# Cross-attention with rotary positions, then a ternary-weight feed-forward block

A Trainium2 kernel in Tile, and a series of changes to it. Each change is traced through the code, then its result is given.

The kernel works on B = 4 batches with S = D = 512, C = 256 and F = 2048. A prologue builds rotary tables and the first queries and keys; then a burst loop walks 32 groups of four heads, eight units each, in which PE forms `logits` some units ahead, DVE takes `maxima`, ScalarE takes exponentials and PE weighs the values. Queries, keys, attended rows and weight signs pass through DRAM tiles on the SP queue, and side work (projections, sums and signs of weight chunks) is queued as chores or put off to a later burst with `put_off`. A manual schedule fixes the order on the named engines, while Tile's slots and tracked accesses order everything else. After the bursts `attn` closes and a second ordered section runs the feed-forward layers, with the last batch's projection in its first steps.

## The inputs

The reference program's inputs, by name, type and shape:

~~~text
x: float32 [4, 512, 512]
ctx_1024: float32 [4, 512, 256]
fside_BxSx2_0: float32 [4, 512, 2]
L0_xattn_Wq: float32 [512, 512]
L0_xattn_Wkv: float32 [256, 1024]
L0_xattn_Wout: float32 [512, 512]
L0_xattn_bout: float32 [512]
L0_ffn_w_fc: float32 [2048, 512]
L0_ffn_w_proj: float32 [512, 2048]
~~~

## The kernel

This version passes the check below.

~~~python
import math
from contextlib import ExitStack
import concourse.bass as bass
import concourse.tile as tile
from concourse import mybir
from concourse._compat import with_exitstack
from concourse.masks import make_identity
F32 = mybir.dt.float32
F32R = mybir.dt.float32r
AF = mybir.ActivationFunctionType
ALU = mybir.AluOpType
AX = mybir.AxisListType
P = 128
HD = 16
HP = 32
KS = 4 * HD
HG = 4
EPS_LN = 1e-5
EPS = 1e-6
Q_B = 128.0
ROPE_BASE = 10000.0
TWO_PI_HI = 6.28125
TWO_PI_LO = 2.0 * math.pi - 6.28125
ROUND = 1.5 * 2.0**23
SIN_MAX = 3.1415925
@with_exitstack
def xattn_ffn(
    ctx: ExitStack,
    tc: tile.TileContext,
    x: bass.AP,
    ctxT: bass.AP,
    pos: bass.AP,
    wq: bass.AP,
    wkv: bass.AP,
    wout: bass.AP,
    bout: bass.AP,
    wfcT: bass.AP,
    wprojT: bass.AP,
    out: bass.AP,
):
    nc = tc.nc
    B, S, D = x.shape
    C = ctxT.shape[1]
    F = wfcT.shape[1]
    NT = S // P
    NTT = B * NT
    KD, KC, KF = D // P, C // P, F // P
    NH = D // HD
    NG = NH // HG
    NS = 4
    NU = NT * HG // 2
    LEAD = 12
    FIRST = 10
    NES = 4
    VS = HD + 1
    FB = F // 512
    XH = 3
    RATE, RATE_END = 1.3, 1.1
    UB = 5
    PSUM = bass.MemoryType.PSUM
    const = ctx.enter_context(tc.tile_pool(name="const", bufs=1))
    big = ctx.enter_context(tc.tile_pool(name="big", bufs=1))
    small = ctx.enter_context(tc.tile_pool(name="small", bufs=4))
    dram = ctx.enter_context(tc.tile_pool(name="dram", bufs=1, space=bass.MemoryType.DRAM))
    x_sb = big.tile([P, NTT, D], F32, name="x_sb")
    wq_sb = big.tile([P, KD, D], F32, name="wq_sb", tag="w0")
    wkv_sb = big.tile([P, KC, 2 * D], F32, name="wkv_sb", tag="w1")
    wout_sb = big.tile([P, KD, D], F32, name="wout_sb")
    bout_sb = const.tile([P, D], F32, name="bout_sb")
    wfc_d = dram.tile([D, F], F32, name="wfc_d")
    wproj_d = dram.tile([F, D], F32, name="wproj_d")
    q_st, k_st = {}, {}
    q_d = [dram.tile([4 * D, S], F32, name=f"q_d{b}") for b in range(B)]
    k_d = [dram.tile([4 * D, S], F32, name=f"k_d{b}") for b in range(B)]
    av_d = [dram.tile([NG * P, S], F32, name=f"av_d{b}") for b in range(B)]
    rden_d = [dram.tile([NH, S], F32, name=f"rden_d{b}") for b in range(B)]
    trig_d = dram.tile([2, 2, HD // 2, B * S], F32, name="trig_d")
    attn = ExitStack()
    apool = attn.enter_context(tc.tile_pool(name="apool", bufs=2))
    ps_s = attn.enter_context(tc.tile_pool(name="ps_s", bufs=3, space=PSUM))
    ps_v = attn.enter_context(tc.tile_pool(name="ps_v", bufs=1, space=PSUM))
    ps_t = attn.enter_context(tc.tile_pool(name="ps_t", bufs=1, space=PSUM))
    ordered = {
        mybir.EngineType.PE,
        mybir.EngineType.DVE,
        mybir.EngineType.Activation,
        mybir.EngineType.SP,
        mybir.EngineType.Pool,
    }
    order = tc.manual_schedule(engines=ordered)
    order.__enter__()
    def load_x(b, t0=0, n=NT):
        nc.sync.dma_start(
            x_sb[:, b * NT + t0 : b * NT + t0 + n, :],
            x[b, t0 * P : (t0 + n) * P, :].rearrange("(t p) d -> p t d", p=P),
        )
    ctx_tiles = {}
    def load_ctx(b):
        ctx_tiles[b] = apool.tile([P, KC, S], F32, name=f"c_sb{b}", tag="c_sb", bufs=1)
        nc.sync.dma_start(ctx_tiles[b], ctxT[b].rearrange("(k p) s -> p k s", p=P))
    def load_columns(dst, w, c0, c1):
        nc.sync.dma_start(dst[:, :, c0:c1], w[:, c0:c1].rearrange("(k p) n -> p k n", p=P))
    TW = B * S // HD * 2
    trig_sb = apool.tile([P, 4, TW], F32, name="trig_sb", tag="es", bufs=NES)
    pos_sb = trig_sb[:, 0, :]
    load_x(0, 0, 1)
    for n in range(2):
        nc.scalar.dma_start(
            pos_sb[n * P // 2 : (n + 1) * P // 2, :],
            pos.rearrange("a (c w) -> a c w", w=TW)
            .unsqueeze(0)
            .to_broadcast([4, 2, B * S // TW, TW]),
        )
    for t in range(1, NT):
        load_x(0, t, 1)
    ctx_tiles[0] = apool.tile([P, KC, S], F32, name="c_sb0", tag="c_sb", bufs=1)
    nc.scalar.dma_start(ctx_tiles[0], ctxT[0].rearrange("(k p) s -> p k s", p=P))
    load_columns(wkv_sb, wkv, 0, P)
    load_columns(wq_sb, wq, 0, P)
    ident = const.tile([P, P], F32, name="ident")
    make_identity(nc, ident)
    ones = const.tile([P, P], F32, name="ones")
    nc.gpsimd.memset(ones, 1.0)
    mhalf = const.tile([P, NT], F32, name="mhalf")
    nc.gpsimd.memset(mhalf, -0.5)
    row = apool.tile([P, P], F32, name="row", tag="avs", bufs=1)
    r4 = row.rearrange("p (n i c) -> p n i c", n=2, i=4)
    for i in range(4):
        nc.gpsimd.memset(r4[:, :, i, :], ROPE_BASE ** (-i / 4.0))
    col = const.tile([P, 2], F32, name="col")
    nc.gpsimd.memset(col[0 : P // 2, 1:2], math.pi / 2)
    nc.gpsimd.memset(col[P // 2 : P, 1:2], 0.0)
    nc.vector.tensor_tensor(row, row, ident, ALU.mult)
    nc.vector.tensor_reduce(col[:, 0:1], row, AX.X, ALU.add)
    mparts = []
    for i in range(2):
        mp = apool.tile([P, NT, P], F32, name=f"mparts{i}", tag=f"mparts{i}", bufs=1)
        nc.gpsimd.memset(mp, 0.0)
        mparts.append(mp)
    sel_col = const.tile([P, 2], F32, name="sel_col")
    sel = const.tile([P, 2, P], F32R, name="sel")
    def make_sel():
        nc.vector.tensor_reduce(
            sel_col,
            ident.rearrange("p (h c) -> p h c", h=2)[:, :, 0:4].rearrange(
                "p h (l r) -> p r h l", r=2
            ),
            AX.XY,
            ALU.add,
        )
        for r in range(2):
            nc.vector.tensor_scalar(sel[:, r, :], ones, sel_col[:, r : r + 1], None, ALU.mult)
    VW = NH * VS + HD
    va = []
    for i in range(2):
        va_i = big.tile([P, NT, VW], F32, name=f"va{i}", tag=f"va{i}")
        nc.gpsimd.memset(va_i, 1.0)
        va.append(va_i)
    def rstd(var, scale, eps, n, name):
        r = small.tile([P, n], F32, name=name, tag=f"rstd{n}")
        nc.gpsimd.tensor_scalar(r, var, scale, eps, ALU.mult, ALU.add)
        nc.gpsimd.tensor_tensor(r, r, mhalf[:, :n], ALU.pow)
        return r
    trig = big.tile([P, 2, 2, S], F32, name="trig", tag="w5")
    def trig_tables():
        ang, turns, sines = (trig_sb[:, n, :] for n in range(1, 4))
        e = nc.vector
        e.tensor_scalar(ang, pos_sb, col[:, 0:1], col[:, 1:2], ALU.mult, ALU.add)
        e.tensor_scalar(turns, ang, 0.5 / math.pi, ROUND, ALU.mult, ALU.add)
        e.tensor_scalar(turns, turns, ROUND, None, ALU.subtract)
        for part in (TWO_PI_HI, TWO_PI_LO):
            e.scalar_tensor_tensor(ang, turns, -part, ang, ALU.mult, ALU.add)
        e.tensor_scalar(ang, ang, SIN_MAX, -SIN_MAX, ALU.min, ALU.max)
        half = P // 2
        nc.scalar.activation(sines, ang, AF.Sin)
        nc.scalar.activation(turns[half:, :], ang[half:, :], AF.Sin, scale=-1.0)
        for n, j, src in ((0, 0, sines), (0, 1, sines), (1, 0, turns), (1, 1, sines)):
            nc.sync.dma_start(
                trig_d[n, j].rearrange("r (c w) -> (r c) w", w=TW),
                src[n * half : (n + 1) * half, :],
            )
    def load_trig(b):
        for n in range(2):
            nc.sync.dma_start(
                trig[:, b % 2, n, :],
                trig_d[n]
                .rearrange("j r t -> (j r) t")[:, b * S : (b + 1) * S]
                .unsqueeze(0)
                .to_broadcast([P // HD, HD, S]),
            )
    later = {}, {}
    def put_off(k, f, end=0):
        later[end].setdefault(k, []).append(f)
    def run(k, end=0):
        for f in later[end].pop(k, []):
            f()
    def bank(name):
        if prologue[0]:
            return ps_s.tile([P, 2, S], F32, name=name, tag="s")[:, 0, :]
        return ps_t.tile([P, S], F32, name=name, tag="t")
    prologue = [True]
    norms = {}
    def norm1(b, t):
        if t == 0:
            norms[b] = [small.tile([P, NT, 2], F32, name=f"mv1_{b}", tag="mv1")]
        mv = norms[b][0]
        st = small.tile([P, 6], F32, name=f"st1_{b}_{t}", tag="st1")
        nc.vector.bn_stats(st, x_sb[:, b * NT + t, :])
        nc.vector.bn_aggr(mv[:, t, :], st)
        if t == NT - 1:
            norms[b].append(rstd(mv[:, :, 1], 1.0, EPS_LN, NT, f"r1_{b}"))
    xh, xT = {}, {}
    def normed(b, t):
        tt = b * NT + t
        mv, r = norms[b]
        xh[b, t] = apool.tile([P, D], F32, name=f"xh{tt}", tag="xh", bufs=XH)
        nc.vector.tensor_scalar(
            xh[b, t], x_sb[:, tt, :], mv[:, t, 0:1], r[:, t : t + 1], ALU.subtract, ALU.mult
        )
    def add_bias(b, t):
        nc.gpsimd.tensor_tensor(
            x_sb[:, b * NT + t, :], x_sb[:, b * NT + t, :], bout_sb, ALU.add
        )
    def product(p, w, x, start, stop):
        for j in range(P // HP):
            nc.tensor.matmul(
                p[j * HP : (j + 1) * HP, :],
                w[:, j * HP : (j + 1) * HP],
                x,
                start=start,
                stop=stop,
            )
    class Chore:
        def __init__(self, name, steps, step, post, cost=1.0, ready=0):
            self.name, self.steps, self.step, self.post = name, steps, step, post
            self.cost, self.ready, self.done = cost, ready, 0
        def go(self):
            if self.done == 0:
                self.p = bank(self.name)
            self.step(self.p, self.done)
            self.done += 1
            return self.done == self.steps
    def tokens(b, t, ready=0):
        def step(tp, _):
            if t == 0:
                xT[b] = big.tile([P, KD, S], F32, name=f"xT{b}", tag="w4")
            for k in range(KD):
                nc.tensor.transpose(
                    tp[:, k * P : (k + 1) * P], xh[b, t][:, k * P : (k + 1) * P], ident
                )
        def post(tp, k):
            put_off(
                k + 1,
                lambda: nc.scalar.copy(
                    xT[b][:, :, t * P : (t + 1) * P], tp.rearrange("p (k n) -> p k n", k=KD)
                ),
            )
            if b > 0 and t + XH < NT:
                put_off(k + 1, lambda: normed(b, t + XH), 1)
        return Chore(f"xtp{b}_{t}", 1, step, post, 0.7, ready)
    stored = set()
    SWAP = [(p // HD) * HD + (p + HD // 2) % HD for p in range(32)]
    def heads(b, n, what):
        name = f"{what}{b}_{n}"
        steps = KD if what == "q" else KC
        def step(p, k):
            src, w = (xT[b], wq_sb) if what == "q" else (ctx_tiles[b], wkv_sb)
            product(p, w[:, k, n * P : (n + 1) * P], src[:, k, :], k == 0, k == steps - 1)
        def post(p, k):
            e = nc.vector if prologue[0] else nc.gpsimd
            rot = apool.tile([P, S], F32, name=f"rot_{name}", tag="rot")
            oth = apool.tile([P, S], F32, name=f"oth_{name}", tag="oth")
            high = apool.tile([P, S], F32R, name=f"sh_{name}", tag="sh")
            low = apool.tile([P, S], F32, name=f"sl_{name}", tag="sl")
            dst = (q_d if what == "q" else k_d)[b][n * 4 * P : (n + 1) * 4 * P, :]
            rows = dst.rearrange("(p k) s -> k p s", k=4)
            def swap():
                nc.vector.stream_shuffle(oth, rot, SWAP)
                e.tensor_tensor(oth, oth, trig[:, b % 2, 1, :], ALU.mult)
                e.tensor_tensor(rot, rot, trig[:, b % 2, 0, :], ALU.mult)
                e.tensor_tensor(rot, rot, oth, ALU.add)
                if not prologue[0]:
                    e.tensor_copy(high, rot)
                    e.tensor_tensor(low, rot, high.bitcast(F32), ALU.subtract)
            def split():
                nc.scalar.copy(high, rot)
                e.tensor_tensor(low, rot, high.bitcast(F32), ALU.subtract)
            def store(part, blocks):
                for i in blocks:
                    nc.sync.dma_start(rows[i], part)
                if part is not high_f:
                    stored.add((b, n, what))
            high_f = high.bitcast(F32)
            hs, ls = ((0, 2), (1, 3)) if what == "q" else ((0, 1), (2, 3))
            put_off(k + 1, lambda: nc.scalar.copy(rot, p))
            put_off(k + 1, swap, 1)
            if prologue[0]:
                put_off(k + 1, split, 1)
            d = 1 if prologue[0] else 4
            put_off(k + d, lambda: store(high_f, hs), 1)
            put_off(k + d + (not prologue[0]), lambda: store(low, ls), 1)
        return Chore(f"{what}p{name}", steps, step, post)
    def values(b, t):
        def step(p, k):
            product(
                p,
                ctx_tiles[b][:, k, t * P : (t + 1) * P],
                wkv_sb[:, k, D : 2 * D],
                k == 0,
                k == KC - 1,
            )
        def post(p, k):
            put_off(
                k + 1,
                lambda: nc.scalar.copy(
                    va[b % 2][:, t, 0 : NH * VS].rearrange("p (h d) -> p h d", d=VS)[:, :, 0:HD],
                    p.rearrange("p (h d) -> p h d", d=HD),
                ),
            )
        return Chore(f"vp{b}_{t}", KC, step, post)
    def load_stacks(i):
        b, g = divmod(i, NG)
        r0 = g * HG * KS
        for n, st, d in (("k", k_st, k_d), ("q", q_st, q_d)):
            st[i] = big.tile([P, 2, S], F32R, name=f"{n}_st{i}", tag=f"{n}_st{i % NS}")
            nc.sync.dma_start(
                st[i].bitcast(F32),
                d[b][r0 : r0 + HG * KS, :].rearrange("(r p) s -> p r s", p=P),
            )
    half_rows = [slice(h * KS, (h + 1) * KS) for h in range(2)]
    mx = {}
    mrows = {}
    def logits(i, u):
        t, r = divmod(u, 2)
        lp = ps_s.tile([P, 2, S], F32, name=f"lp{i}_{u}", tag="s")
        for h, rows in enumerate(half_rows):
            nc.tensor.matmul(
                lp[:, h, :],
                q_st[i][rows, r, t * P : (t + 1) * P],
                k_st[i][rows, r, :],
                start=True,
                stop=True,
            )
        return lp
    def maxima(i, u, lp):
        t, r = divmod(u, 2)
        if u == 0:
            mx[i] = small.tile([P, NT, 2, 2], F32, name=f"mx{i}", tag="mx")
        nc.vector.tensor_reduce(mx[i][:, t, :, r], lp, AX.X, ALU.max, negate=True)
        if u == NU - 1:
            mp = mparts[i % 2].rearrange("p t (h c) -> p t h c", h=2)
            high = mp[:, :, :, 0:2]
            nc.vector.tensor_copy(high.bitcast(F32R), mx[i])
            nc.vector.tensor_tensor(
                mp[:, :, :, 2:4].bitcast(F32R), mx[i], high, ALU.subtract
            )
    def place_maxima(i):
        def step(tp, _):
            for t in range(NT):
                nc.tensor.transpose(tp[:, t * P : (t + 1) * P], mparts[i % 2][:, t, :], ident)
        def post(tp, k):
            mrows[i] = apool.tile([P, S], F32R, name=f"mrows{i}", tag="mrows")
            put_off(k + 1, lambda: nc.scalar.copy(mrows[i], tp))
        return Chore(f"mtp{i}", 1, step, post, 0.7)
    def exponentials(i, u):
        c, r = divmod(u, 2)
        sp = ps_s.tile([P, 2, S], F32, name=f"sp{i}_{u}", tag="s")
        for h, rows in enumerate(half_rows):
            nc.tensor.matmul(
                sp[:, h, :],
                k_st[i][rows, r, c * P : (c + 1) * P],
                q_st[i][rows, r, :],
                start=True,
                stop=False,
            )
        for h, rows in enumerate(half_rows):
            nc.tensor.matmul(
                sp[:, h, :], sel[rows, r, :], mrows[i][rows, :], start=False, stop=True
            )
        es = apool.tile([P, 2, S], F32, name=f"es{i}_{u}", tag="es", bufs=NES)
        nc.scalar.activation(es, sp, AF.Exp, scale=1.0 / math.sqrt(HD))
        return es
    def weigh(i, c, es, av):
        b, g = divmod(i, NG)
        for r in range(2):
            for h in range(2):
                j = 2 * r + h
                v0 = (g * HG + j) * VS
                nc.tensor.matmul(
                    av[j * HP : (j + 1) * HP, :],
                    va[b % 2][:, c, v0 : v0 + HP],
                    es[r][:, h, :],
                    start=c == 0,
                    stop=c == NT - 1,
                )
    aT = {}
    def attended(i, av, k):
        b, g = divmod(i, NG)
        n = g // 2
        avs = apool.tile([P, S], F32, name=f"avs{i}", tag="avs", bufs=1)
        nc.scalar.copy(avs, av)
        nc.sync.dma_start(av_d[b][g * P : (g + 1) * P, :], avs)
        if g == 0:
            aT[b] = big.tile([P, KD, S], F32, name=f"aT{b}", tag="aT", bufs=2)
        if g % 2 == 0:
            return
        rows = av_d[b][n * 2 * P : (n + 1) * 2 * P, :].rearrange("(h r) s -> h r s", r=HP)
        W = 2 * HG * S // P
        den = small.tile([P, W], F32, name=f"den{i}", tag="den", bufs=2)
        rec = rden_d[b][n * 2 * HG : (n + 1) * 2 * HG, :]
        def fetch():
            nc.sync.dma_start(den, rows[:, HD, :].rearrange("h (q w) -> h q w", w=W))
            nc.sync.dma_start(aT[b][:, n, :], rows[:, 0:HD, :])
        def invert():
            nc.vector.reciprocal(den, den)
            nc.sync.dma_start(rec.rearrange("h (q w) -> (h q) w", w=W), den)
        def spread():
            rb = big.tile([P, S], F32, name=f"rb{i}", tag="rb")
            nc.sync.dma_start(rb, rec.unsqueeze(1).to_broadcast([2 * HG, HD, S]))
            nc.gpsimd.tensor_tensor(aT[b][:, n, :], aT[b][:, n, :], rb, ALU.mult)
        put_off(k + 2, fetch, 1)
        put_off(k + 6, invert, 1)
        put_off(k + 7, spread, 1)
    def projected(b, t, ready=0):
        def step(p, k):
            product(
                p,
                aT[b][:, k, t * P : (t + 1) * P],
                wout_sb[:, k, :],
                k == 0,
                k == KD - 1,
            )
        tt = b * NT + t
        def post(p, k):
            put_off(
                k + 1, lambda: nc.vector.tensor_tensor(x_sb[:, tt, :], p, x_sb[:, tt, :], ALU.add)
            )
        return Chore(f"op{b}_{t}", KD, step, post, 1.0, ready)
    NW = F // P
    wsums = const.tile([P, 2 * NW], F32, name="wsums")
    gam_fc = const.tile([P, 3], F32, name="gam_fc")
    gam_pr = const.tile([P, 3], F32, name="gam_pr")
    def chunk(c):
        if c < NW:
            k, n = divmod(c, FB)
            rows, cols = slice(k * P, (k + 1) * P), slice(n * 512, (n + 1) * 512)
            return wfcT[rows, cols], wfc_d[rows, cols], gam_fc
        rows = slice((c - NW) * P, (c - NW + 1) * P)
        return wprojT[rows, :], wproj_d[rows, :], gam_pr
    def sum_chunk(c, k):
        w = apool.tile([P, D], F32, name=f"wm{c}", tag="wch", bufs=4)
        nc.sync.dma_start(w, chunk(c)[0])
        put_off(
            k + 4,
            lambda: nc.vector.tensor_reduce(
                wsums[:, c : c + 1], w, AX.X, ALU.add, apply_absolute_value=True
            ),
            1,
        )
    def sign_chunk(c, k):
        w = apool.tile([P, D], F32, name=f"ws{c}", tag="wch", bufs=4)
        src, dst, gam = chunk(c)
        nc.sync.dma_start(w, src)
        low = apool.tile([P, D], F32, name=f"low{c}", tag="low", bufs=1)
        def signs():
            nc.vector.scalar_tensor_tensor(w, w, gam[:, 1:2], low, ALU.is_gt, ALU.subtract)
        put_off(k + 2, lambda: nc.gpsimd.tensor_scalar(low, w, gam[:, 2:3], None, ALU.is_lt), 1)
        put_off(k + 5, signs, 1)
        put_off(k + 6, lambda: nc.sync.dma_start(dst, w), 1)
    def mean_abs(layer, gam):
        total = small.tile([P, 1], F32, name=f"total{layer}", tag="total")
        nc.vector.tensor_reduce(
            total, wsums[:, layer * NW : (layer + 1) * NW], AX.X, ALU.add
        )
        def step(gp, _):
            nc.tensor.matmul(gp[:, 0:1], ones, total, start=True, stop=True)
        def post(gp, k):
            def f():
                nc.vector.tensor_scalar(gam[:, 0:1], gp[:, 0:1], 1.0 / (F * D), None, ALU.mult)
                nc.vector.tensor_scalar(gam[:, 1:2], gam[:, 0:1], EPS, 0.5, ALU.add, ALU.mult)
                nc.vector.tensor_scalar(gam[:, 2:3], gam[:, 1:2], -1.0, None, ALU.mult)
            put_off(k + 1, f)
        return Chore(f"gp{layer}", 1, step, post, 0.3)
    wproj_sb = {}
    def load_second(i):
        for n in "kq":
            f = len(wproj_sb)
            w = big.tile([P, 2, D], F32R, name=f"wproj{f}", tag=f"{n}_st{i % NS}")
            nc.sync.dma_start(
                w.bitcast(F32),
                wproj_d[f * P : (f + 2) * P, :].rearrange("(k p) n -> p k n", p=P),
            )
            for k in range(2):
                wproj_sb[f + k] = w[:, k, :]
    mv1, f1, dT = {}, {}, {}
    def stats(i):
        st = small.tile([P, 6], F32, name=f"st2_{i}", tag="st2")
        mv1[i] = small.tile([P, 2], F32, name=f"mv2_{i}", tag="mv2")
        nc.vector.bn_stats(st, x_sb[:, i, :])
        nc.vector.bn_aggr(mv1[i], st)
        f1[i] = rstd(mv1[i][:, 1:2], 1.0 + EPS, EPS * EPS_LN, 1, f"r_a{i}")
    def prepare(i, pool, tag, bufs=2):
        d = pool.tile([P, D], F32, name=f"d{i}", tag=tag, bufs=bufs)
        nc.vector.tensor_scalar(
            d, x_sb[:, i, :], mv1[i][:, 0:1], f1[i], ALU.subtract, ALU.mult
        )
        return d
    def first_T(i, d, tp):
        b, t = divmod(i, NT)
        if t == 0:
            dT[b] = (
                big.tile([P, KD, S], F32R, name=f"dTh{b}", tag="aT", bufs=2),
                big.tile([P, KD, S], F32R, name=f"dTl{b}", tag=f"va{b % 2}"),
            )
        for k in range(KD):
            nc.tensor.transpose(tp[:, k, :], d[:, k * P : (k + 1) * P], ident)
        def split():
            high, low = (x[:, :, t * P : (t + 1) * P] for x in dT[b])
            nc.scalar.copy(high, tp)
            nc.vector.tensor_tensor(low, tp, high.bitcast(F32), ALU.subtract)
        return split
    def first_chore(t, ready):
        split = []
        def step(p, _):
            split.append(first_T(t, first_d.pop(t), p.rearrange("p (k n) -> p k n", k=KD)))
        return Chore(f"tp_d{t}", 1, step, lambda p, k: put_off(k + 1, split[0]), 0.7, ready)
    n_groups = B * NG
    n_units = n_groups * NU
    k0 = -1000
    def chore(c):
        nonlocal k0
        while not c.go():
            pass
        c.post(c.p, k0)
        k0 += 1
        run(k0)
        run(k0, 1)
    trig_tables()
    for t in range(NT):
        norm1(0, t)
    load_trig(0)
    load_columns(wkv_sb, wkv, D, 2 * D)
    load_columns(wkv_sb, wkv, P, D)
    load_columns(wq_sb, wq, P, D)
    for t in range(XH):
        normed(0, t)
    prologue[0] = False
    first_keys = heads(0, 0, "k")
    while not first_keys.go():
        pass
    prologue[0] = True
    for t in range(NT):
        chore(tokens(0, t))
        if t + XH < NT:
            normed(0, t + XH)
    first_keys.post(first_keys.p, k0)
    chore(heads(0, 0, "q"))
    load_stacks(0)
    load_stacks(1)
    for what in "kq":
        chore(heads(0, 1, what))
    make_sel()
    load_x(1)
    nc.sync.dma_start(bout_sb, bout.to_broadcast([P, D]))
    prologue[0] = False
    lps = {}
    fill = [values(0, t) for t in range(NT)]
    for n in range(FIRST + 1):
        k0 += 1
        run(k0)
        if n < FIRST:
            lps[n] = logits(*divmod(n, NU))
        if n > 0:
            maxima(*divmod(n - 1, NU), lps.pop(n - 1))
        run(k0, 1)
        if fill:
            if fill[0].go():
                fill[0].post(fill[0].p, k0)
                fill.pop(0)
        if n == NU + 1:
            c = place_maxima(0)
            c.go()
            c.post(c.p, k0)
    assert not fill
    nc.sync.dma_start(wout_sb, wout.rearrange("(k p) n -> p k n", p=P))
    k0 += 1
    for d in later:
        for k in sorted(d):
            d.setdefault(max(k - k0, 0), []).extend(d.pop(k))
    stream = []
    done = FIRST
    for s in range(n_units):
        stream.append(("s", s))
        lead = LEAD + 1 if s < n_units - 3 * NU else LEAD + 3
        for _ in range(2):
            if done < min(s + lead, n_units):
                stream.append(("l", done))
                done += 1
    bursts = [stream[j : j + 3] for j in range(0, len(stream), 3)]
    burst_of = {x: k for k, burst in enumerate(bursts) for x in burst}
    def when(i, u=0):
        return burst_of["s", i * NU + u]
    def prepared(b, ready):
        yield [tokens(b, t, ready) for t in range(NT)] + [
            heads(b, n, w) for n in range(2) for w in "kq"
        ] + [values(b, t) for t in range(NT)]
        yield [heads(b, 2, w) for w in "kq"]
        yield [heads(b, 3, w) for w in "kq"]
    def projections(b):
        return [projected(b, t, when((b + 1) * NG + 2, 4)) for t in range(NT)]
    queue = [heads(0, n, w) for n in (2, 3) for w in "kq"]
    queue += sum(prepared(1, when(2)), [])
    a, c2, c3 = prepared(2, when(NG))
    op = projections(0)
    queue += a + op[:2] + c2 + op[2:] + c3
    a, c2, c3 = prepared(3, when(2 * NG))
    queue += a + projections(1) + c2 + c3
    n_prep = len(queue)
    queue += projections(2)
    queue += [first_chore(t, when(n_groups - 2, 2 * t + 1) + 1) for t in range(NT)]
    n_queue = len(queue)
    loads_behind = {
        f"kpk{b}_3": lambda b=b: (load_ctx(b + 1), load_trig(b + 1)) for b in range(B - 1)
    }
    wanted = []
    urgent = []
    due = []
    av, es, first_d = {}, {}, {}
    open_chore = None
    credit = 0.0
    for k, burst in enumerate(bursts):
        run(k)
        for kind, s in burst:
            i, u = divmod(s, NU)
            if kind == "l":
                lp = logits(i, u)
                maxima(i, u, lp)
                if u == NU - 1:
                    urgent.append((k + 1, place_maxima(i)))
                continue
            b, g = divmod(i, NG)
            if i == 0 and u in (2, 5):
                wanted.append(2 + u // 4)
            if u == 6 and 4 <= i + 3 < n_groups:
                wanted.append(i + 3)
            while wanted and {(wanted[0] // NG, wanted[0] % NG // 2, w) for w in "kq"} <= stored:
                load_stacks(wanted.pop(0))
            if i in (0, 4) and u == 0:
                load_x(2 + i // 4)
            if u % 2 == 0 and (b == 0 and g == 0 or b < 2 and g == 5):
                norm1(b + 1 + (g > 0), u // 2)
            if u % 2 == 0 and u // 2 < XH and (b == 0 and g == 1 or b < 2 and g == 7):
                normed(b + 1 + (g > 1), u // 2)
            if g == 5 and u % 2 == 0:
                add_bias(b, u // 2)
            if u in (2, 6):
                c = 2 * i + u // 4
                if c < 2 * NW:
                    sum_chunk(c, k)
                c -= 18
                if 0 <= c < 2 * NW:
                    sign_chunk(c, k)
            if u == 6 and i in (8, 16):
                urgent.append((k, mean_abs(i // 8 - 1, (gam_fc, gam_pr)[i // 8 - 1])))
            if b == B - 1:
                if g >= NG - NS and u == NU - 1:
                    load_second(i)
                if g == 4 and u == 0:
                    wfc_sb = []
                    for n, tag in enumerate(("w0", "w1", "w4", "w5")):
                        wfc_sb.append(big.tile([P, F], F32R, name=f"wfc{n}", tag=tag))
                        nc.sync.dma_start(wfc_sb[n].bitcast(F32), wfc_d[n * P : (n + 1) * P, :])
                if g == 5 and u < NT:
                    stats(u)
                if g == 6 and u % 2 == 0:
                    first_d[u // 2] = prepare(u // 2, apool, "xh", XH)
            es[u] = exponentials(i, u)
            if u % 2:
                due.append((k + 1, i, u // 2, (es[u - 1], es[u])))
        run(k, 1)
        while due and due[0][0] <= k:
            _, j, c, e = due.pop(0)
            if c == 0:
                av[j] = ps_v.tile([P, S], F32, name=f"av{j}", tag="v")
            weigh(j, c, e, av[j])
            if c == NT - 1:
                put_off(k + 1, lambda j=j, k=k: attended(j, av.pop(j), k + 1))
        credit = min(credit + (RATE if n_queue - len(queue) < n_prep else RATE_END), 3.0)
        used_bank = False
        next_urgent = urgent[0][0] if urgent else 10**6
        g_next = min(
            (burst_of["l", j * NU + NU - 1] + 1
             for j in range(n_groups)
             if ("l", j * NU + NU - 1) in burst_of and burst_of["l", j * NU + NU - 1] + 1 >= k),
            default=10**6,
        )
        next_urgent = min(next_urgent, g_next)
        while True:
            if open_chore is None:
                if urgent and urgent[0][0] <= k:
                    if used_bank:
                        break
                    open_chore = urgent.pop(0)[1]
                    open_chore.urgent = True
                elif queue and queue[0].ready <= k and not used_bank and credit >= queue[0].cost:
                    c = queue[0]
                    if next_urgent <= k or c.steps > 2.2 * (next_urgent - k):
                        break
                    open_chore = queue.pop(0)
                    open_chore.urgent = False
                else:
                    break
            left = open_chore.steps - open_chore.done
            must = open_chore.urgent or next_urgent - k <= 1
            if not must and credit < open_chore.cost:
                break
            credit -= open_chore.cost
            if open_chore.go():
                if open_chore.name in loads_behind:
                    put_off(k + 1, loads_behind[open_chore.name], 1)
                open_chore.post(open_chore.p, k)
                open_chore = None
                used_bank = True
    assert not queue and not urgent and open_chore is None, (len(queue), len(urgent))
    for _, j, c, e in due:
        weigh(j, c, e, av[j])
    left = sorted(later[0].keys() | later[1].keys())
    attended(n_groups - 1, av.pop(n_groups - 1), left[-1])
    for k in left:
        run(k)
        run(k, 1)
    nc.scalar.activation(small.tile([P, 1], F32, name="gelu_1", tag="gelu_1"), ones[:, 0:1], AF.Gelu)
    left = sorted(later[1])
    run(left[0], 1)
    order.__exit__(None, None, None)
    attn.close()
    fpool = ctx.enter_context(tc.tile_pool(name="fpool", bufs=2))
    ps_h = ctx.enter_context(tc.tile_pool(name="ps_h", bufs=2, space=PSUM))
    ps_o = ctx.enter_context(tc.tile_pool(name="ps_o", bufs=1, space=PSUM))
    ps_x = ctx.enter_context(tc.tile_pool(name="ps_x", bufs=1, space=PSUM))
    ps_m = ctx.enter_context(tc.tile_pool(name="ps_m", bufs=1, space=PSUM))
    ones_r = fpool.tile([P, P], F32R, name="ones_r", bufs=1)
    wsum = fpool.tile([P, D], F32, name="wsum", bufs=1)
    hid, parts, acc, fin, outs, opre = {}, {}, {}, {}, {}, {}
    def xbank(name):
        return ps_x.tile([P, KD, P], F32, name=name, tag="x")
    def first(b, f):
        hp = ps_h.tile([P, S], F32, name=f"hp{b}_{f}", tag="h")
        for k in range(KD):
            for half in range(2):
                nc.tensor.matmul(
                    hp,
                    wfc_sb[k][:, f * P : (f + 1) * P],
                    dT[b][half][:, k, :],
                    start=half == 0 and k == 0,
                    stop=half == 1 and k == KD - 1,
                )
        hid[b, f] = fpool.tile([P, S], F32, name=f"h{b}_{f}", tag="h", bufs=3)
        nc.scalar.activation(hid[b, f], hp, AF.Gelu, scale=gam_fc[:, 0:1])
    def split(b, f):
        x = hid.pop((b, f))
        high = fpool.tile([P, S], F32R, name=f"hh{b}_{f}", tag="hh", bufs=UB)
        nc.scalar.copy(high, x)
        low = fpool.tile([P, S], F32R, name=f"hl{b}_{f}", tag="hl", bufs=UB)
        if f == 0:
            acc[b] = [
                fpool.tile([P, S], F32, name=f"acc{n}{b}", tag=f"acc{n}") for n in range(2)
            ]
            nc.scalar.activation(acc[b][1], x, AF.Square)
            nc.vector.tensor_tensor(low, x, high.bitcast(F32), ALU.subtract)
            acc[b].append(x)
        else:
            sq = fpool.tile([P, S], F32, name=f"sq{b}_{f}", tag="sq")
            nc.scalar.activation(sq, x, AF.Square)
            old = acc[b].pop() if f == 1 else acc[b][0]
            nc.vector.tensor_tensor(acc[b][0], old, x, ALU.add)
            nc.vector.tensor_tensor(low, x, high.bitcast(F32), ALU.subtract)
            nc.vector.tensor_tensor(acc[b][1], acc[b][1], sq, ALU.add)
        parts[b, f] = (high, low)
    def second(b, f, t):
        if f == 0 and t == 0:
            outs[b] = [
                ps_o.tile([P, D], F32, name=f"fp{b}_{i}", tag=f"o{i}") for i in range(NT)
            ]
        for half in range(2):
            nc.tensor.matmul(
                outs[b][t],
                parts[b, f][half][:, t * P : (t + 1) * P],
                wproj_sb[f],
                start=half == 0 and f == 0,
                stop=half == 1 and f == KF - 1,
            )
    def column_sums():
        p = ps_m.tile([P, D], F32, name="wsp", tag="m")
        for f in range(KF):
            nc.tensor.matmul(p, ones_r, wproj_sb[f], start=f == 0, stop=f == KF - 1)
        nc.scalar.copy(wsum, p)
    def totals(b):
        p = ps_m.tile([P, 2, NT], F32, name=f"tot{b}", tag="m")
        for n in range(2):
            for t in range(NT):
                nc.tensor.matmul(
                    p[:, n, t : t + 1],
                    acc[b][n][:, t * P : (t + 1) * P],
                    ones[:, 0:1],
                    start=True,
                    stop=True,
                )
        m = small.tile([P, 3, NT], F32, name=f"m{b}", tag="m")
        nc.vector.tensor_scalar(m[:, 0, :], p[:, 0, :], -1.0 / F, None, ALU.mult)
        nc.vector.tensor_scalar(m[:, 1, :], p[:, 1, :], 1.0 / F, None, ALU.mult)
        nc.gpsimd.tensor_tensor(m[:, 2, :], m[:, 0, :], m[:, 0, :], ALU.mult)
        nc.gpsimd.tensor_tensor(m[:, 1, :], m[:, 1, :], m[:, 2, :], ALU.subtract)
        nc.gpsimd.tensor_scalar(m[:, 1, :], m[:, 1, :], 0.0, None, ALU.max)
        r = rstd(m[:, 1, :], 1.0, EPS, NT, f"r_b{b}")
        nc.gpsimd.tensor_tensor(r, r, gam4, ALU.mult)
        fin[b] = (m, r)
    def centered(b, t):
        o = fpool.tile([P, D], F32, name=f"o{b}_{t}", tag="o", bufs=4)
        nc.vector.scalar_tensor_tensor(
            o, wsum, fin[b][0][:, 0, t : t + 1], outs[b][t], ALU.mult, ALU.add
        )
        opre[b, t] = o
    def finish(b, t):
        o = opre.pop((b, t))
        nc.vector.scalar_tensor_tensor(
            o, o, fin[b][1][:, t : t + 1], x_sb[:, b * NT + t, :], ALU.mult, ALU.add
        )
        nc.sync.dma_start(out[b, t * P : (t + 1) * P, :], o)
    ordered = {mybir.EngineType.PE, mybir.EngineType.DVE, mybir.EngineType.Activation}
    with tc.manual_schedule(engines=ordered):
        gam4 = small.tile([P, NT], F32, name="gam4", tag="gam4")
        nc.gpsimd.tensor_scalar(gam4, ones[:, 0:NT], gam_pr[:, 0:1], None, ALU.mult)
        steps = [(b, f) for b in range(B) for f in range(KF)]
        todo = list(steps)
        after = {}
        ds = {}
        hold = 0
        def behind(n, f):
            after.setdefault(n, []).append(f)
        for n, s in enumerate(left[1:]):
            behind(2 + n, lambda s=s: run(s, 1))
        for n in range(len(steps) + 4):
            on = n < len(steps)
            if on:
                b, f = steps[n]
                first(b, f)
                split(b, f)
                if f == KF - 1 and b + 1 < B:
                    behind(n + 1, lambda b=b: totals(b))
            if on and b == 0 and 6 <= f < 6 + NT:
                t = f - 6
                p = xbank(f"op{B - 1}_{t}").rearrange("p k n -> p (k n)")
                for k in range(KD):
                    nc.tensor.matmul(
                        p,
                        aT[B - 1][:, k, t * P : (t + 1) * P],
                        wout_sb[:, k, :],
                        start=k == 0,
                        stop=k == KD - 1,
                    )
                i = (B - 1) * NT + t
                nc.vector.tensor_tensor(x_sb[:, i, :], p, x_sb[:, i, :], ALU.add)
            if on and b + 1 < B:
                at = (10, 11, 13, 14) if b == 0 else (6, 9, 12, 14)
                for t in range(NT):
                    i = (b + 1) * NT + t
                    if f == at[t] - 4:
                        stats(i)
                    elif f == at[t] - 2:
                        ds[i] = prepare(i, fpool, "d")
                    elif f == at[t]:
                        first_T(i, ds.pop(i), xbank(f"tp_d{i}"))()
            if n == 3:
                nc.vector.tensor_copy(ones_r, ones)
            if n == 7:
                column_sums()
            count = 0
            while todo and count < 2 and n >= hold:
                sb, sf = todo[0]
                m = sb * KF + sf
                if on and n - m < 2:
                    break
                if sb == B - 1 and sf >= KF - 2:
                    break
                todo.pop(0)
                count += 1
                for t in range(NT):
                    second(sb, sf, t)
                if sf == KF - 1:
                    hold = n + 3
                    for t in range(NT):
                        behind(n, lambda b=sb, t=t: centered(b, t))
                        behind(n + 1 + t, lambda b=sb, t=t: finish(b, t))
                    break
            for x in after.pop(n, []):
                x()
            if not on and len(todo) == 2:
                break
        for n in sorted(after):
            for x in after[n]:
                x()
        for t in range(NT):
            for sb, sf in todo:
                second(sb, sf, t)
            if t == 0:
                totals(B - 1)
            centered(B - 1, t)
            if t > 0:
                finish(B - 1, t - 1)
        finish(B - 1, NT - 1)
def kernel(
    x,
    ctx_1024,
    fside_BxSx2_0,
    L0_xattn_Wq,
    L0_xattn_Wkv,
    L0_xattn_Wout,
    L0_xattn_bout,
    L0_ffn_w_fc,
    L0_ffn_w_proj,
):
    import numpy as np
    import concourse.bacc as bacc
    from concourse.bass_utils import run_bass_kernel_spmd
    D = np.shape(x)[-1]
    def by_pair(w):
        w = np.asarray(w)
        w = w.reshape(w.shape[0], D // HD, 2, 4, 2).transpose(0, 1, 4, 3, 2)
        return w.reshape(w.shape[0], D)
    wkv = np.asarray(L0_xattn_Wkv)
    arrays = {
        "x": np.asarray(x),
        "ctxT": np.asarray(ctx_1024).transpose(0, 2, 1),
        "pos": np.asarray(fside_BxSx2_0).reshape(-1, 2).T,
        "wq": by_pair(L0_xattn_Wq),
        "wkv": np.concatenate([by_pair(wkv[:, :D]), wkv[:, D:]], axis=1),
        "wout": np.asarray(L0_xattn_Wout),
        "bout": np.asarray(L0_xattn_bout).reshape(1, D),
        "wfcT": np.asarray(L0_ffn_w_fc).T,
        "wprojT": np.asarray(L0_ffn_w_proj).T,
    }
    arrays = {f"in_{k}": np.ascontiguousarray(a) for k, a in arrays.items()}
    nc = bacc.Bacc("TRN2", target_bir_lowering=False, num_devices=1)
    args = [
        nc.dram_tensor(k, a.shape, mybir.dt.from_np(a.dtype), kind="ExternalInput").ap()
        for k, a in arrays.items()
    ]
    args.append(nc.dram_tensor("out", np.shape(x), F32, kind="ExternalOutput").ap())
    with tile.TileContext(nc) as tc:
        xattn_ffn(tc, *args)
    r = run_bass_kernel_spmd(nc, [arrays], core_ids=[0])
    return r.results[0]["out"]
~~~

## The check

Each version is built for the chip and then run in the instruction-level simulator with its race detector on. The run must end, and the outputs must be finite and agree with the reference within bounds. A version can fail by a data race (a PSUM bank conflict among them), a semaphore race, a deadlock, NaN or inf, wrong values, a read of memory that it has not written, or a refusal by the build. The simulator fills memory that was never written with NaN and refuses most reads of bytes that still belong to an earlier tile. Tile gives a tile its slot at its first write; tiles of one tag take their slots in the order in which the code first writes them, while other ready work may be reordered; a deadlock over slots is found when the kernel is built.

## Change 1, to the kernel above

~~~diff
--- before.py
+++ after.py
@@ -50,7 +50,6 @@
     NS = 4
     NU = NT * HG // 2
     LEAD = 12
-    FIRST = 10
     NES = 4
     VS = HD + 1
     FB = F // 512
@@ -85,7 +84,6 @@
         mybir.EngineType.DVE,
         mybir.EngineType.Activation,
         mybir.EngineType.SP,
-        mybir.EngineType.Pool,
     }
     order = tc.manual_schedule(engines=ordered)
     order.__enter__()
@@ -556,28 +554,29 @@
     first_keys.post(first_keys.p, k0)
     chore(heads(0, 0, "q"))
     load_stacks(0)
-    load_stacks(1)
-    for what in "kq":
-        chore(heads(0, 1, what))
     make_sel()
     load_x(1)
     nc.sync.dma_start(bout_sb, bout.to_broadcast([P, D]))
+    for t in range(NT):
+        chore(values(0, t))
     prologue[0] = False
     lps = {}
-    fill = [values(0, t) for t in range(NT)]
-    for n in range(FIRST + 1):
+    fill = [heads(0, 1, "k"), heads(0, 1, "q")]
+    for n in range(LEAD + 2):
         k0 += 1
+        if n == 8:
+            load_stacks(1)
         run(k0)
-        if n < FIRST:
+        if n < LEAD:
             lps[n] = logits(*divmod(n, NU))
-        if n > 0:
+        if n > 0 and n - 1 < LEAD:
             maxima(*divmod(n - 1, NU), lps.pop(n - 1))
         run(k0, 1)
-        if fill:
+        if fill and n < LEAD - 2:
             if fill[0].go():
                 fill[0].post(fill[0].p, k0)
                 fill.pop(0)
-        if n == NU + 1:
+        if n == LEAD:
             c = place_maxima(0)
             c.go()
             c.post(c.p, k0)
@@ -588,14 +587,10 @@
         for k in sorted(d):
             d.setdefault(max(k - k0, 0), []).extend(d.pop(k))
     stream = []
-    done = FIRST
     for s in range(n_units):
         stream.append(("s", s))
-        lead = LEAD + 1 if s < n_units - 3 * NU else LEAD + 3
-        for _ in range(2):
-            if done < min(s + lead, n_units):
-                stream.append(("l", done))
-                done += 1
+        if s + LEAD < n_units:
+            stream.append(("l", s + LEAD))
     bursts = [stream[j : j + 3] for j in range(0, len(stream), 3)]
     burst_of = {x: k for k, burst in enumerate(bursts) for x in burst}
     def when(i, u=0):
~~~

The change drops Pool from the manual order, computes `values(0, t)` before the opening loop and `heads(0, 1, ...)` inside it, and keeps `logits` exactly `LEAD` units ahead. Two things are to be checked: whether each `load_stacks` follows the `heads` stores it reads and precedes the `logits` that use it, and whether unordered `gpsimd` work gets its slots without a cycle against the ordered engines.

`heads(b, n, ...)` writes rows 512n to 512n + 511, which serve groups 2n and 2n + 1. `chore(heads(0, 0, "q"))` codes the last stores before `load_stacks(0)`, and `load_stacks(1)` stands at n = 8, ahead of `logits(1, 0)`. `heads(0, 1, "q")` ends at n = 5, so its low store falls at n = 10; group 2 loads at unit 2 and is first used beside unit 4. Group 4 is wanted at unit 14; `heads(0, 2, "q")` ends in burst 5, stores last in burst 10, the `stored` gate opens at unit 17, and its logits stand beside unit 20. Batch 1's first heads need about 15 credits at 1.3 a burst, with 24 bursts left before group 8 is wanted.

In the bursts `gpsimd` first writes `sh`, `sl`, `low` and the `rstd` tiles. An `sh` or `sl` slot is freed by an earlier chore's SP store, which is coded ahead of the new chore's own stores. `low` is freed by the previous chunk's `signs`, which DVE reaches before the next chunk's `signs`. Tags `rstd4` and `rstd1` each have four slots for the four tiles made by then. Each wait points to an earlier tile, and an unordered Pool instruction that waits holds back its dependents, later tiles of its tag and the slots of the tiles it reads, but not Pool's other ready work.

Verdict: it passes the check.

Result: the version passed the check.

## Change 2, to the kernel above

~~~diff
--- before.py
+++ after.py
@@ -448,7 +448,7 @@
         rows = slice((c - NW) * P, (c - NW + 1) * P)
         return wprojT[rows, :], wproj_d[rows, :], gam_pr
     def sum_chunk(c, k):
-        w = apool.tile([P, D], F32, name=f"wm{c}", tag="wch", bufs=4)
+        w = apool.tile([P, D], F32, name=f"wm{c}", tag="wch", bufs=3)
         nc.sync.dma_start(w, chunk(c)[0])
         put_off(
             k + 4,
@@ -458,7 +458,7 @@
             1,
         )
     def sign_chunk(c, k):
-        w = apool.tile([P, D], F32, name=f"ws{c}", tag="wch", bufs=4)
+        w = apool.tile([P, D], F32, name=f"ws{c}", tag="wch", bufs=3)
         src, dst, gam = chunk(c)
         nc.sync.dma_start(w, src)
         low = apool.tile([P, D], F32, name=f"low{c}", tag="low", bufs=1)
~~~

The change reduces tag `wch`, shared by `sum_chunk` and `sign_chunk`, from four slots to three. Two things are to be checked: whether three slots cover the `wch` tiles alive while `sum_chunk` and `sign_chunk` run in the same bursts, and whether the ordered SP queue can issue the store put off to `k + 6` before any load that needs the slot it frees.

For 18 <= c < 32 one unit loads sum chunk c and sign chunk c - 18, every four units. A sum tile is held to k + 4, a sign tile to k + 6. From unit 2 to unit 232, unit s is stream entry 2s + 2, so units 94, 98 and 102 fall in bursts 63, 66 and 68. At unit 102, sign chunks 5 and 6 hold two slots until their stores in bursts 69 and 72. Sum chunk 25 takes the slot freed by sign chunk 4, and the load of sign chunk 7 finds none.

Both sign stores stand behind that load on the ordered SP queue. Only the `tensor_reduce` of sum chunk 25, on DVE at burst 72, could free a slot. Group 11 ends at unit 95 in burst 64, so `attended` runs at 66 and puts `fetch` at 68 and `invert` at 72. `invert` was put off before the reduce, so `nc.vector.reciprocal(den, den)` precedes it on DVE. That reciprocal needs `den` from `fetch`, which `run(68, 1)` codes behind the stuck load. The load waits for the reduce, the reduce for the reciprocal, the reciprocal for `fetch`, and `fetch` for the load.

Verdict: it deadlocks.

Result: the version deadlocked.

~~~text
DeadlockException: Deadlock detected!
Tile ws7_2810 (needed by I-2811, InstDMACopy from kernel.py::463) is waiting for a slot of tag 'wch' of pool 'apool' (bufs=3); all of that tag's slots are held by wm25_2808, ws5_2639, ws6_2730.
Tile sp13_7_3038 (needed by I-3039, InstMatmult from kernel.py::369) is waiting for a slot of tag 's' of pool 'ps_s' (bufs=3); all of that tag's slots are held by lp15_0_2973, lp15_1_2985, lp15_2_3034.
If the tiles on a line above must be live at the same time, raise bufs= for their tag or give some of them another tag.
  line 950, in kernel: with tile.TileContext(nc) as tc:
~~~

## Change 3, on top of change 1

~~~diff
--- before.py
+++ after.py
@@ -121,7 +121,7 @@
     nc.gpsimd.memset(ones, 1.0)
     mhalf = const.tile([P, NT], F32, name="mhalf")
     nc.gpsimd.memset(mhalf, -0.5)
-    row = apool.tile([P, P], F32, name="row", tag="avs", bufs=1)
+    row = apool.tile([P, P], F32, name="row", tag="avs")
     r4 = row.rearrange("p (n i c) -> p n i c", n=2, i=4)
     for i in range(4):
         nc.gpsimd.memset(r4[:, :, i, :], ROPE_BASE ** (-i / 4.0))
@@ -395,7 +395,7 @@
     def attended(i, av, k):
         b, g = divmod(i, NG)
         n = g // 2
-        avs = apool.tile([P, S], F32, name=f"avs{i}", tag="avs", bufs=1)
+        avs = apool.tile([P, S], F32, name=f"avs{i}", tag="avs")
         nc.scalar.copy(avs, av)
         nc.sync.dma_start(av_d[b][g * P : (g + 1) * P, :], avs)
         if g == 0:
@@ -446,7 +446,7 @@
         rows = slice((c - NW) * P, (c - NW + 1) * P)
         return wprojT[rows, :], wproj_d[rows, :], gam_pr
     def sum_chunk(c, k):
-        w = apool.tile([P, D], F32, name=f"wm{c}", tag="wch", bufs=4)
+        w = apool.tile([P, D], F32, name=f"wm{c}", tag="wch", bufs=3)
         nc.sync.dma_start(w, chunk(c)[0])
         put_off(
             k + 4,
@@ -456,15 +456,14 @@
             1,
         )
     def sign_chunk(c, k):
-        w = apool.tile([P, D], F32, name=f"ws{c}", tag="wch", bufs=4)
+        w = apool.tile([P, D], F32, name=f"ws{c}", tag="wch", bufs=3)
         src, dst, gam = chunk(c)
         nc.sync.dma_start(w, src)
         low = apool.tile([P, D], F32, name=f"low{c}", tag="low", bufs=1)
-        def signs():
-            nc.vector.scalar_tensor_tensor(w, w, gam[:, 1:2], low, ALU.is_gt, ALU.subtract)
-        put_off(k + 2, lambda: nc.gpsimd.tensor_scalar(low, w, gam[:, 2:3], None, ALU.is_lt), 1)
-        put_off(k + 5, signs, 1)
-        put_off(k + 6, lambda: nc.sync.dma_start(dst, w), 1)
+        nc.gpsimd.tensor_scalar(low, w, gam[:, 2:3], None, ALU.is_lt)
+        nc.gpsimd.tensor_scalar(w, w, gam[:, 1:2], None, ALU.is_gt)
+        nc.gpsimd.tensor_tensor(w, w, low, ALU.subtract)
+        put_off(k + 4, lambda: nc.sync.dma_start(dst, w), 1)
     def mean_abs(layer, gam):
         total = small.tile([P, 1], F32, name=f"total{layer}", tag="total")
         nc.vector.tensor_reduce(
~~~

The change gives `avs` two slots and `wch` three, computes the signs in `sign_chunk` on `gpsimd` at once, and stores them at `k + 4`. Two things are to be checked: whether `gam_fc` and `gam_pr` are written before the first `sign_chunk` that reads each, and whether a `wch` slot can be released for every load in the order given to SP.

Up to unit 244, unit s is stream entry 2s. Sum chunk 15 is reduced in burst 45, and `mean_abs(0, gam_fc)` is called at unit 70 in burst 46. `place_maxima(9)` takes the bank in that burst, so the matmul runs in 47 and `f` writes `gam_fc` in `run(48)`. The first `sign_chunk` stands at unit 74, burst 49. For `gam_pr` the call is at unit 134, burst 89, the write is in `run(90)`, and the first reader is at unit 138, burst 92. Both are written first.

While sums and signs overlap, each event loads two `wch` tiles and events lie two or three bursts apart. At the next event the previous sum and sign tiles hold two slots and the new sum takes the third. The new sign load then waits for the previous sum's reduce on DVE, one or two bursts later in code. `fetch` precedes `invert` by four bursts, so no reciprocal before that reduce needs a `fetch` behind the load. Stacks wanted at unit 6 of a group are loaded ahead of the chunk loads there, and their logits begin six units later, so no `maxima` before that reduce needs a stack behind the load. By the second event, five or six bursts on, the first sign's store at `k + 4` is already ahead on SP. `low` is freed by `gpsimd` itself. `avs` gains the 2 KiB that `wch` gives up.

Verdict: it passes the check.

Result: the version passed the check.

## Change 4, on top of change 3

~~~diff
--- before.py
+++ after.py
@@ -53,7 +53,7 @@
     NES = 4
     VS = HD + 1
     FB = F // 512
-    XH = 3
+    XH = 4
     RATE, RATE_END = 1.3, 1.1
     UB = 5
     PSUM = bass.MemoryType.PSUM
@@ -99,8 +99,7 @@
     def load_columns(dst, w, c0, c1):
         nc.sync.dma_start(dst[:, :, c0:c1], w[:, c0:c1].rearrange("(k p) n -> p k n", p=P))
     TW = B * S // HD * 2
-    trig_sb = apool.tile([P, 4, TW], F32, name="trig_sb", tag="es", bufs=NES)
-    pos_sb = trig_sb[:, 0, :]
+    pos_sb = apool.tile([P, TW], F32, name="pos_sb", tag="pos", bufs=1)
     load_x(0, 0, 1)
     for n in range(2):
         nc.scalar.dma_start(
@@ -161,7 +160,9 @@
         return r
     trig = big.tile([P, 2, 2, S], F32, name="trig", tag="w5")
     def trig_tables():
-        ang, turns, sines = (trig_sb[:, n, :] for n in range(1, 4))
+        ang, turns, sines = (
+            apool.tile([P, TW], F32, name=n, tag=n, bufs=1) for n in ("ang", "turns", "sines")
+        )
         e = nc.vector
         e.tensor_scalar(ang, pos_sb, col[:, 0:1], col[:, 1:2], ALU.mult, ALU.add)
         e.tensor_scalar(turns, ang, 0.5 / math.pi, ROUND, ALU.mult, ALU.add)
@@ -253,10 +254,7 @@
                     xT[b][:, :, t * P : (t + 1) * P], tp.rearrange("p (k n) -> p k n", k=KD)
                 ),
             )
-            if b > 0 and t + XH < NT:
-                put_off(k + 1, lambda: normed(b, t + XH), 1)
         return Chore(f"xtp{b}_{t}", 1, step, post, 0.7, ready)
-    stored = set()
     SWAP = [(p // HD) * HD + (p + HD // 2) % HD for p in range(32)]
     def heads(b, n, what):
         name = f"{what}{b}_{n}"
@@ -286,16 +284,13 @@
             def store(part, blocks):
                 for i in blocks:
                     nc.sync.dma_start(rows[i], part)
-                if part is not high_f:
-                    stored.add((b, n, what))
-            high_f = high.bitcast(F32)
             hs, ls = ((0, 2), (1, 3)) if what == "q" else ((0, 1), (2, 3))
             put_off(k + 1, lambda: nc.scalar.copy(rot, p))
             put_off(k + 1, swap, 1)
             if prologue[0]:
                 put_off(k + 1, split, 1)
             d = 1 if prologue[0] else 4
-            put_off(k + d, lambda: store(high_f, hs), 1)
+            put_off(k + d, lambda: store(high.bitcast(F32), hs), 1)
             put_off(k + d + (not prologue[0]), lambda: store(low, ls), 1)
         return Chore(f"{what}p{name}", steps, step, post)
     def values(b, t):
@@ -539,18 +534,11 @@
     load_columns(wkv_sb, wkv, D, 2 * D)
     load_columns(wkv_sb, wkv, P, D)
     load_columns(wq_sb, wq, P, D)
-    for t in range(XH):
+    for t in range(NT):
         normed(0, t)
-    prologue[0] = False
-    first_keys = heads(0, 0, "k")
-    while not first_keys.go():
-        pass
-    prologue[0] = True
+    chore(heads(0, 0, "k"))
     for t in range(NT):
         chore(tokens(0, t))
-        if t + XH < NT:
-            normed(0, t + XH)
-    first_keys.post(first_keys.p, k0)
     chore(heads(0, 0, "q"))
     load_stacks(0)
     make_sel()
@@ -616,7 +604,6 @@
     loads_behind = {
         f"kpk{b}_3": lambda b=b: (load_ctx(b + 1), load_trig(b + 1)) for b in range(B - 1)
     }
-    wanted = []
     urgent = []
     due = []
     av, es, first_d = {}, {}, {}
@@ -634,17 +621,15 @@
                 continue
             b, g = divmod(i, NG)
             if i == 0 and u in (2, 5):
-                wanted.append(2 + u // 4)
+                load_stacks(2 + u // 4)
             if u == 6 and 4 <= i + 3 < n_groups:
-                wanted.append(i + 3)
-            while wanted and {(wanted[0] // NG, wanted[0] % NG // 2, w) for w in "kq"} <= stored:
-                load_stacks(wanted.pop(0))
+                load_stacks(i + 3)
             if i in (0, 4) and u == 0:
                 load_x(2 + i // 4)
-            if u % 2 == 0 and (b == 0 and g == 0 or b < 2 and g == 5):
-                norm1(b + 1 + (g > 0), u // 2)
-            if u % 2 == 0 and u // 2 < XH and (b == 0 and g == 1 or b < 2 and g == 7):
-                normed(b + 1 + (g > 1), u // 2)
+            if b == 0 and g < 2 and u % 2 == 0:
+                (norm1 if g == 0 else normed)(1, u // 2)
+            if b < 2 and g >= 6 and u % 2 == 0:
+                (norm1 if g == 6 else normed)(b + 2, u // 2)
             if g == 5 and u % 2 == 0:
                 add_bias(b, u // 2)
             if u in (2, 6):
@@ -718,11 +703,10 @@
     assert not queue and not urgent and open_chore is None, (len(queue), len(urgent))
     for _, j, c, e in due:
         weigh(j, c, e, av[j])
-    left = sorted(later[0].keys() | later[1].keys())
-    attended(n_groups - 1, av.pop(n_groups - 1), left[-1])
-    for k in left:
+    for k in sorted(later[0].keys() | later[1].keys()):
         run(k)
         run(k, 1)
+    attended(n_groups - 1, av.pop(n_groups - 1), 0)
     nc.scalar.activation(small.tile([P, 1], F32, name="gelu_1", tag="gelu_1"), ones[:, 0:1], AF.Gelu)
     left = sorted(later[1])
     run(left[0], 1)
~~~

The change sets `XH` to 4, gives the position and angle tables their own tiles, removes the `stored` gate, and reorders the first keys, the norms and the last `attended`. Two things are to be checked: whether SBUF holds the added `xh` slot and four table tiles, and whether each ungated `load_stacks` comes after the `heads` stores to the `q_d` and `k_d` rows it reads.

In the version it starts from, `apool` takes 62 KiB per partition: `es` 16, `rot`, `oth`, `sh` and `sl` together 16, `xh` 6, `wch` 6, `c_sb`, `avs`, the `mparts` pair and `mrows` 4 each, `low` 2. The fourth `xh` slot adds 2 KiB. `pos`, `ang`, `turns` and `sines` are [P, 256] tiles of 1 KiB each, and `es` keeps its size because `exponentials` fills it. The sum is 68 KiB. `big` takes 139.5 KiB and `const` with `small` about 6, while the Trainium skill's page "SBUF — State Buffer" gives about 208 usable. Some 62 KiB remain, so `apool` cannot be placed.

A second fault lies in the ungated loads. `load_stacks(4)` stands at unit 14, in the body of burst 9, and reads rows 1024 to 1279 of `q_d[0]`. `heads(0, 2, "q")` finishes in burst 5, so its stores run after the bodies of bursts 9 and 10. The load would read rows never written. That could show only in a run, and the build stops earlier, when it cannot place the pool.

Verdict: the build refuses it.

Result: the version was refused by the build.

~~~text
ValueError: Not enough space for pool "apool" with 68 kb per partition, max_allocated=0 in MemoryType.SB. There was 62.1875 kb per partition left
  Pool allocated at kernel.py:78
  line 929, in kernel: xattn_ffn(tc, *args)
~~~

## Change 5, on top of change 3

~~~diff
--- before.py
+++ after.py
@@ -121,7 +121,7 @@
     nc.gpsimd.memset(ones, 1.0)
     mhalf = const.tile([P, NT], F32, name="mhalf")
     nc.gpsimd.memset(mhalf, -0.5)
-    row = apool.tile([P, P], F32, name="row", tag="avs")
+    row = apool.tile([P, P], F32, name="row", tag="avs", bufs=1)
     r4 = row.rearrange("p (n i c) -> p n i c", n=2, i=4)
     for i in range(4):
         nc.gpsimd.memset(r4[:, :, i, :], ROPE_BASE ** (-i / 4.0))
@@ -395,7 +395,7 @@
     def attended(i, av, k):
         b, g = divmod(i, NG)
         n = g // 2
-        avs = apool.tile([P, S], F32, name=f"avs{i}", tag="avs")
+        avs = apool.tile([P, S], F32, name=f"avs{i}", tag="avs", bufs=1)
         nc.scalar.copy(avs, av)
         nc.sync.dma_start(av_d[b][g * P : (g + 1) * P, :], avs)
         if g == 0:
@@ -641,10 +641,10 @@
                 load_stacks(wanted.pop(0))
             if i in (0, 4) and u == 0:
                 load_x(2 + i // 4)
-            if u % 2 == 0 and (b == 0 and g == 0 or b < 2 and g == 5):
-                norm1(b + 1 + (g > 0), u // 2)
-            if u % 2 == 0 and u // 2 < XH and (b == 0 and g == 1 or b < 2 and g == 7):
-                normed(b + 1 + (g > 1), u // 2)
+            if b == 0 and g < 2 and u % 2 == 0 and (g == 0 or u // 2 < XH):
+                (norm1 if g == 0 else normed)(1, u // 2)
+            if b < 2 and g >= 6 and u % 2 == 0 and (g == 6 or u // 2 < XH):
+                (norm1 if g == 6 else normed)(b + 2, u // 2)
             if g == 5 and u % 2 == 0:
                 add_bias(b, u // 2)
             if u in (2, 6):
@@ -718,11 +718,10 @@
     assert not queue and not urgent and open_chore is None, (len(queue), len(urgent))
     for _, j, c, e in due:
         weigh(j, c, e, av[j])
-    left = sorted(later[0].keys() | later[1].keys())
-    attended(n_groups - 1, av.pop(n_groups - 1), left[-1])
-    for k in left:
+    for k in sorted(later[0].keys() | later[1].keys()):
         run(k)
         run(k, 1)
+    attended(n_groups - 1, av.pop(n_groups - 1), 0)
     nc.scalar.activation(small.tile([P, 1], F32, name="gelu_1", tag="gelu_1"), ones[:, 0:1], AF.Gelu)
     left = sorted(later[1])
     run(left[0], 1)
~~~

The change returns `avs` to one slot, moves later batches' `norm1` from group 5 to group 6, and calls the last `attended` after the put-off work has drained. Two things are to be checked: whether `norms` and `xh` are written before the `normed` and `tokens` that read them, and whether the last group's `fetch`, `invert` and `spread` run in order before `aT` is projected.

For batch 1, `norm1` stays in group 0 and `normed` in group 1. For batches 2 and 3, groups 6 and 14 call `norm1` at u = 0, 2, 4 and 6, and the call with t = 3 appends the `rstd` tile. Groups 7 and 15 then call `normed` for t = 0 to 2, ending at units 60 and 124. `tokens` becomes ready at units 64 and 128. `normed(b, 3)` is put off one burst behind `tokens(b, 0)`, whose transposes free its `xh` slot; `tokens(b, 3)` is at least three bursts behind, since at most one chore finishes per burst. Every write comes first. The single `avs` slot is freed by the SP store coded one group earlier.

The drain adds no work: only `attended` puts more off, and group 30 returns at `if g % 2 == 0`. `attended` for group 31 with key 0 then puts `fetch` at 2, `invert` at 6 and `spread` at 7, so `left` is [2, 6, 7]. `run(left[0], 1)` issues `fetch`, and `behind(2 + n, ...)` places the others at steps 2 and 3. The last projection reads `aT[B - 1]` at steps 6 to 9, behind `spread`.

Verdict: it passes the check.

Result: the version passed the check.

## Change 6, on top of change 3

~~~diff
--- before.py
+++ after.py
@@ -539,18 +539,11 @@
     load_columns(wkv_sb, wkv, D, 2 * D)
     load_columns(wkv_sb, wkv, P, D)
     load_columns(wq_sb, wq, P, D)
-    for t in range(XH):
+    for t in range(NT):
         normed(0, t)
-    prologue[0] = False
-    first_keys = heads(0, 0, "k")
-    while not first_keys.go():
-        pass
-    prologue[0] = True
+    chore(heads(0, 0, "k"))
     for t in range(NT):
         chore(tokens(0, t))
-        if t + XH < NT:
-            normed(0, t + XH)
-    first_keys.post(first_keys.p, k0)
     chore(heads(0, 0, "q"))
     load_stacks(0)
     make_sel()
@@ -641,10 +634,10 @@
                 load_stacks(wanted.pop(0))
             if i in (0, 4) and u == 0:
                 load_x(2 + i // 4)
-            if u % 2 == 0 and (b == 0 and g == 0 or b < 2 and g == 5):
-                norm1(b + 1 + (g > 0), u // 2)
-            if u % 2 == 0 and u // 2 < XH and (b == 0 and g == 1 or b < 2 and g == 7):
-                normed(b + 1 + (g > 1), u // 2)
+            if b == 0 and g < 2 and u % 2 == 0 and (g == 0 or u // 2 < XH):
+                (norm1 if g == 0 else normed)(1, u // 2)
+            if b < 2 and g >= 6 and u % 2 == 0 and (g == 6 or u // 2 < XH):
+                (norm1 if g == 6 else normed)(b + 2, u // 2)
             if g == 5 and u % 2 == 0:
                 add_bias(b, u // 2)
             if u in (2, 6):
@@ -718,11 +711,10 @@
     assert not queue and not urgent and open_chore is None, (len(queue), len(urgent))
     for _, j, c, e in due:
         weigh(j, c, e, av[j])
-    left = sorted(later[0].keys() | later[1].keys())
-    attended(n_groups - 1, av.pop(n_groups - 1), left[-1])
-    for k in left:
+    for k in sorted(later[0].keys() | later[1].keys()):
         run(k)
         run(k, 1)
+    attended(n_groups - 1, av.pop(n_groups - 1), 0)
     nc.scalar.activation(small.tile([P, 1], F32, name="gelu_1", tag="gelu_1"), ones[:, 0:1], AF.Gelu)
     left = sorted(later[1])
     run(left[0], 1)
~~~

The change issues all `NT` calls of `normed(0, t)` and the first keys before any `tokens`, moves later `norm1` calls to group 6, and calls the last `attended` after the drain. Two things are to be checked: whether the fourth `xh` tile can get one of `XH` slots without a cycle between DVE and PE, and whether the last group's `fetch`, `invert` and `spread` precede its projection.

`normed(0, 0)` to `normed(0, 2)` fill the three `xh` slots, and DVE then waits at `normed(0, 3)` until PE has transposed `xh[0, 0]`. On PE the first keys stand ahead of that transpose. Their matmuls read `ctx_tiles[0]` and `wkv_sb`, which DMAs fill, and their bank is the first of three `ps_s` slots. `tokens(0, 0)` takes the second slot and needs `ident`, filled earlier in the prologue, and `xh[0, 0]`, which DVE writes before it waits. PE therefore reaches the transposes, the slot is freed, and DVE goes on to the keys' `stream_shuffle`. The fourth bank use needs only the ScalarE copy of the keys into `rot`, which waits for no later DVE work. No cycle exists.

The drain leaves `later` empty, since group 30 is even and its `attended` puts nothing off. Group 31 with key 0 puts `fetch` at 2, `invert` at 6 and `spread` at 7. `fetch` runs at once; `enumerate(left[1:])` sets `invert` at step 2 and `spread` at step 3. The projection occupies steps 6 to 9. The moved `norm1` calls end in groups 6 and 14, one group before their `normed`.

Verdict: it passes the check.

Result: the version passed the check.
